# A change to a kernel

A Trainium2 kernel in raw Bass. Each change is traced through the code before it is run; then its result is given, and at the end why.

## The inputs

From the reference program:

~~~python
kernel_name = 'mk_macaron_d1_jaxref_r4_9d4e77'
~~~

The reference program's inputs, by name, type and shape:

~~~text
L0_attn_x: float32 [8, 512, 256]
L0_attn_weight: float32 [4096, 256]
L0_ffn_wqkv: float32 [2, 256, 1536]
L0_ffn_q_scale: float32 [2, 64]
L0_ffn_k_scale: float32 [2, 64]
L0_ffn_wo: float32 [2, 512, 256]
L0_ffn_ln_g: float32 [2, 256]
L0_ffn_ln_b: float32 [2, 256]
L0_ffn_w1: float32 [2, 256, 1364]
L0_ffn_b1: float32 [2, 1364]
L0_ffn_w2: float32 [2, 682, 256]
L0_ffn_b2: float32 [2, 256]
~~~

## The kernel

This version passes the check below. Parts that the changes do not touch are left out, as marked.

~~~python
from contextlib import ExitStack
import numpy as np
import concourse.bass as bass
from concourse import mybir
ALU = mybir.AluOpType
ACT = mybir.ActivationFunctionType
AX = mybir.AxisListType
F32 = mybir.dt.float32
F32R = mybir.dt.float32r
P = 128
B, N, D = 8, 512, 256
NT = N // P
KD = D // P
HEADS, DH = 8, 64
PAIRS = HEADS // 2
INNER = HEADS * DH
HID = int(D * 4 * 2 / 3)
FJ = HID // P
HR = HID - FJ * P
# ... lines 20 to 22 left out
LAYERS = 2
ROUNDS = LAYERS * B
UNITS = HEADS
GH = 16
GS = D // GH
GSCALE = float(GS) ** -0.5
MASKED = -1e37
SHIFTED = P - 16
PE_STEPS = ("S0 -a2 -g3 S1 -w0 -g4 S2 -a3 -w1 S3 T0 -w2 T1 -a4 S4 T2 A0 S5 A1 A2 S6 T3 -w3 S7 T4 A3 -w4 +z0 +z1 "
            "-g5 A4 T5 +q0 +k0 A5 T6 -w5 +k1 +q1 T7 W0 +q2 A6 W1 A7 W2 +Q0 W3 B +K0 +k2 +v0 +K1 +Q1 +k3 +q3 +v1 "
            "+Q2 +v2 +v3 n0 n1 +Q3 g0 a0 g1 +K2 a1 g2 +K3").split()
ACT_STEPS = ("-G2 -G3 E0 -u2 E1 i0 E2 i2 H0 -G4 -u3 H1 E3 i1 -u4 H2 E4 E5 H3 O0 E6 O1 H4 E7 +zh0 +zh1 -G5 H5 +sq0 "
             "-u5 +sk0 +sk1 H6 +sq1 O2 H7 f0 +sq2 O3 f1 +Kc0 +Qc0 +sk2 +sk3 +vh0 +sq3 +Qc1 +Qc2 +vh1 +vh2 +Kc1 nh0 "
             "nh1 G0 f2 u0 G1 +Qc3 +vh3 +Kc2 +Kc3 u1").split()
DVE_STEPS = ("-y0 c3 Y -y1 X0 -y2 X1 X2 R0 i0 -y3 R1 R2 L0 X3 i2 L1 -y4 X4 i1 L2 R3 X5 R4 X6 L3 P0 R5 X7 L4 P1 R6 "
             "+zl0 R7 +zl1 -y5 L5 +rq0 +rk0 +ss0 -F -e L6 +rk1 +ss1 P2 +rq1 L7 +c0 +c1 f0 P3 f1 +rq2 x l B +rk2 "
             "+ss2 r +rk3 +rq3 j0 j1 nl0 nl1 +ss3 +c2 f2").split()
POOL_STEPS = ("-ul1 -ul2 N0 N1 N2 N3 -ul3 N4 -ul4 N5 N6 N7 -ul5 +b0 +d0 +p0 +p1 +d1 +b1 +d2 +b2 s +d3 +b3 +p2 +p3 "
              "ul0").split()
PE_DRAIN = "-g3 -a2 -w0 -a3 -g4 -w1 -a4 -g5 -w2 -w3 -w4 -w5".split()
ACT_DRAIN = "-G2 -G3 -u2 -G4 -u3 -G5 -u4 -u5".split()
AHEAD_PE = {22: "+z0 +z1", 26: "+q0", 27: "+k0", 29: "+q1", 30: "+k1", 35: "+Q0", 36: "+q2", 37: "+K0", 38: "+k2",
            43: "+Q1", 44: "+q3", 45: "+K1", 46: "+k3", 51: "+v0", 52: "+Q2", 53: "+v1", 54: "+K2", 55: "+v2",
            56: "+Q3", 57: "+v3", 58: "+K3"}
AHEAD_ACT = {22: "+zh0 +zh1", 27: "+sq0", 28: "+sk0", 30: "+sq1", 31: "+sk1", 36: "+Qc0", 37: "+sq2", 38: "+Kc0",
             39: "+sk2", 44: "+Qc1", 45: "+sq3", 46: "+Kc1", 47: "+sk3", 52: "+vh0", 53: "+Qc2", 54: "+vh1",
             55: "+Kc2", 56: "+vh2", 57: "+Qc3", 58: "+vh3", 59: "+Kc3"}
AHEAD_DVE = {22: "+zl0 +zl1", 27: "+rq0", 28: "+rk0", 29: "+ss0", 30: "+rq1", 31: "+rk1", 32: "+ss1",
             34: "+c0", 36: "+c1", 37: "+rq2", 39: "+rk2", 40: "+ss2", 45: "+rq3", 47: "+rk3", 48: "+ss3",
             49: "+c2", 53: "+c3", 54: "+Y"}
AHEAD_POOL = {28: "+b0", 29: "+d0", 30: "+b1", 31: "+pq0", 32: "+pk0", 33: "+d1", 34: "+pq1", 35: "+pk1", 38: "+b2",
              40: "+d2", 41: "+pq2", 42: "+pk2", 46: "+b3", 48: "+d3", 49: "+pq3", 50: "+pk3"}
BEGUN_PE, BEGUN_ACT = {64: "S0", 66: "S1"}, {66: "E0", 68: "E1"}
# ... lines 56 to 61 stand in the diff
    for token in table:
        ahead = (token[0] == "+") - (token[0] == "-")
        if ahead > 0 and not nxt or ahead < 0 and not prev:
            continue
        name = token.lstrip("+-")
        kind = name.rstrip("0123456789")
        yield kind, int(name[len(kind):] or 0), n + ahead
def unit(u):
    pair, half = u // 2, u % 2
# ... lines 71 to 75 left out
def rotary_tables():
    f = np.float32
    half = np.arange(0, DH, 2, dtype=f)
# ... lines 79 to 83 left out
    power = (t - f(N // 2)) / f(P // 2)
# ... lines 85 to 93 left out
def build(nc, ctx, x, g_w, wqkv, q_scale, k_scale, wo, ln_g, ln_b, w1, b1, w2, b2, tables, out):
# ... lines 95 to 98 left out
    def need(eng, s, value):
        if isinstance(value, int) and value <= 0:
            return
        eng.wait_ge(s, value)
    def need_apart(eng, *waits):
        for s, v in waits:
            need(eng, s, v)
            eng.sem_inc(S["apart"], 1)
    def f32(ap):
# ... lines 108 to 113 stand in the diff
                ap[:, whole:whole + P].rearrange("p (c d) -> p c d", c=2)[:, :, 0:HR]]
    def w1_columns(ap):
        halves = ap.rearrange("p (c d) -> p c d", c=2)
        return [halves[:, :, 0:FJ * P], halves[:, :, FJ * P:HID]]
    def tokens(ap, row):
        if isinstance(row, int):
            return ap[row].rearrange("(t p) d -> p t d", p=P)
        return ap[bass.ds(row, 1)].rearrange("o (t p) d -> p (o t) d", p=P)
    ident = sb("ident", [P, P])
# ... lines 123 to 134 left out
    raw = probs[:].rearrange("p a b c -> p (a b c)")
    wbuf = [sb(f"wbuf{r}", [P, 3 * INNER]) for r in range(2)]
    gx = [sb(f"gx{r}", [P, NT, D]) for r in range(2)]
    gn = sb("gn", [P, NT, D])
# ... lines 139 to 145 left out
    rq = sb("rq", [P, 2, NT, HEADS])
# ... lines 147 to 169 left out
    sq = [squares[:, w, :] for w in range(2)]
# ... lines 171 to 182 left out
    G_CHUNKS = 8
# ... lines 184 to 187 left out
    gaT_ = [sb(f"gaT{r}", [P, N], F32R, glb_mem) for r in range(2)]
    flat_wo = [w_[:].rearrange("p k d -> p (k d)") for w_ in wo_s]
    flat_w1 = [w_[:].rearrange("p k d -> p (k d)") for w_ in w1_s]
    flat_w2 = [w_[:].rearrange("p k d -> p (k d)") for w_ in w2_s]
# ... lines 192 to 198 stand in the diff
    ge = sb("ge", [P, 4, N], c=glb_mem)
    ges = [sb(f"ge_{s}", [P, 4, N], F32R, glb_mem) for s in ("hi", "lo")]
    gz = sb("gz", [P, GH, NT], c=glb_mem)
    grz = sb("grz", [P, GH, NT], c=glb_mem)
    gout = gn
    glb_mem.close()
    psum = ctx.enter_context(nc.psum_tensor("psum", [P, 8, N], F32))
    RB = [psum[:, 0, :], psum[:, 1, :]]
    TB = [psum[:, 2, :], psum[:, 3, :]]
# ... lines 208 to 211 left out
    names = """apart consts x0_out x0_stats x0_var x0_rs x0_z stage
        w_in0 w_in1 w_hi w_lo w_small rope_ok bias_mm bias_ok
        x_in xmid_in x_stored shift_in xold_in
        pe_z pe_q pe_k pe_v pe_qt pe_kt pe_s pe_p pe_av pe_wo pe_n pe_g pe_a pe_w2
        act_z act_sq act_sk act_v act_qt act_kt act_exp act_p act_av act_n act_gate act_u
# ... lines 217 to 225 stand in the diff
        eng.drain().then_inc(S["stage"], 1)
        eng.wait_ge(S["stage"], 5 * (k + 1))
    block = ctx.enter_context(nc.Block())
    def rounds(eng, call, start, a_round, first, last):
        n0 = call * ROUNDS
# ... lines 231 to 233 left out
        a_round(n0, prev=False, load=2 * call)
# ... lines 235 to 259 left out
    G_STEPS = GH * NT
# ... lines 261 to 273 left out
    LAG_W = LAG_O + NT
    LAG_OUT = 5 - (NT - 1)
# ... lines 276 to 282 stand in the diff
    END_ST, END_VAR, END_POW, END_N = LAG_END, LAG_END + 1, LAG_END + 1, LAG_END + 3
    @block.sync
    def _(sp):
        for b in range(B):
            sp.dma_start(x_all[:, b * NT:(b + 1) * NT, :], tokens(x, b)).then_inc(S[f"x0_in{b}"], 16)
        def chunk(k, dst_src):
            if k >= 2:
                sp.wait_ge(S["w_lo"], k - 1)
            for dst, src in dst_src:
                sp.dma_start(dst, src).then_inc(S[f"w_in{k % 2}"], 16)
# ... lines 293 to 309 left out
        def w_vectors(stage):
# ... lines 311 to 314 left out
            for c in range(2):
                lo = HID * (1 - c)
                sp.dma_start(b1v[:, c, 0:FJ], b1[l, lo:lo + FJ * P].rearrange("(j p) -> p j", p=P)
                             ).then_inc(S["w_small"], 16)
                p0 = P // 2 * (1 - c)
# ... lines 320 to 336 left out
        def x_ahead(m, stored):
# ... lines 338 to 341 left out
            sp.dma_start(xnext[:], tokens(stream, m)).then_inc(S["x_in"], 16)
        def x_residual(m):
            need_apart(sp, (S["x_stored"], 16 * m))
            sp.dma_start(xmid[:], tokens(stream, m)).then_inc(S["xmid_in"], 16)
        def shift(m):
# ... lines 347 to 349 left out
            sp.dma_start(nrm[1:SHIFTED + 1, :, P:D], xmid[0:SHIFTED, :, P:D]).then_inc(S["shift_in"], 16)
            sp.dma_start(nrm[SHIFTED + 1:P, :, P:D], xmid[SHIFTED:P - 1, :, P:D]).then_inc(S["shift_in"], 16)
            sp.dma_start(nrm[0:1, 1:NT, P:D], xmid[P - 1:P, 0:NT - 1, P:D]).then_inc(S["shift_in"], 16)
        def x_old(m, call):
            need_apart(sp, (S["pe_n"], KD * (m + 1)))
            before_ = x if call == 0 else x_mid[1]
            sp.dma_start(nrm[:], tokens(before_, m - call * ROUNDS - B)).then_inc(S["xold_in"], 16)
        def keep(m, final, call):
            need_apart(sp, (S["dve_w2"], 2 * m + 2))
            if final:
                after = x_mid[0] if call == 0 else out
# ... lines 361 to 366 stand in the diff
        for call in range(2):
# ... lines 368 to 373 stand in the diff
                    w_qkv(switch)
                if load is not None:
                    if load % LAYERS:
                        w_o(load)
                    w_1(load, 0)
                if nxt:
                    x_ahead(n + 1, 16 * (n + 2 - B) if final or switch is not None or load is not None and load % LAYERS else None)
                if load is not None:
                    w_vectors(load)
                    w_1(load, 1)
                if prev:
                    keep(n - 1, final, call)
                x_residual(n)
                if load is not None:
# ... lines 388 to 398 stand in the diff
                if call == 1:
                    sp.wait_ge(S["x_stored"], 16 * (m + 1))
                stage_end(sp, 1 + call)
            rounds(sp, call, start, a_round, first, last)
            if call == 0:
                sp.sem_inc(S["g_out"], 1)
                for c in range(2, G_CHUNKS):
                    w_g(c)
                sp.wait_ge(S["x_stored"], 16 * ROUNDS)
                def store(b, r):
                    need_apart(sp, (S["g_acc"], NT * GH * (b + 1)))
                    sp.dma_start(tokens(x_mid[1], b), gx[r][:]).then_inc(S["g_sum"], 16)
# ... lines 411 to 419 stand in the diff
                            need_apart(sp, (S["g_sum"], 16 * b))
# ... lines 421 to 426 stand in the diff
                sp.wait_ge(S["g_out"], 16 * B + 1)
                sp.wait_ge(S["g_w"], GH * B)
    @block.gpsimd
    def _(pool):
# ... lines 431 to 445 left out
        for half in range(2):
            cols = slice(half * B * NT // 2, (half + 1) * B * NT // 2)
# ... lines 448 to 452 left out
        def some_steps(n, prev, nxt, only=None, part=slice(None), table=POOL_STEPS):
            for kind, i, m in steps(table, n, prev, nxt, only, part):
                if kind == "b":
                    pool.wait_ge(S["dve_rq"], NT * m + i + 1)
                    nc.gpsimd.tensor_tensor(m1[0][i % 2], m1[0][i % 2], m2[0], ALU.add).then_inc(S["pool_q"], 1)
                if kind == "d":
                    pool.wait_ge(S["dve_rk"], NT * m + i + 1)
                    nc.gpsimd.tensor_tensor(m1[1][i % 2], m1[1][i % 2], m2[1], ALU.add).then_inc(S["pool_k"], 1)
                if kind == "p":
                    pool.wait_ge(S["dve_ssq"], NT * m + i + 1)
                    need(pool, S["dve_scale"], m)
                    nc.gpsimd.tensor_tensor(rinv[:, i, :], ssq[:, i, :], minus_half[:], ALU.pow
                                            ).then_inc(S["pool_r"], 1)
                if kind in ("pq", "pk"):
                    cols = slice(0, HEADS) if kind == "pq" else slice(HEADS, 2 * HEADS)
                    pool.wait_ge(S["dve_ssq"], NT * m + i + 1)
                    need(pool, S["dve_scale"], m)
                    last = nc.gpsimd.tensor_tensor(rinv[:, i, cols], ssq[:, i, cols], minus_half[:, cols], ALU.pow)
                    if kind == "pk":
                        last.then_inc(S["pool_r"], 1)
                if kind == "N":
                    need_apart(pool, (S["dve_rz"], UNITS * m + i + 1))
                    heads, blocks = unit(i)
                    for side, h in enumerate(heads):
                        for b, t in enumerate(blocks):
                            a = P if t == 0 else 0
                            pu = probs[:, i % 3, 2 * side + b, a:]
                            last = nc.gpsimd.tensor_scalar(pu, pu, rz[:, h, t:t + 1], 1.0, ALU.mult, ALU.mult)
                    last.then_inc(S["pool_n"], 1)
# ... lines 482 to 487 stand in the diff
                    nc.gpsimd.tensor_tensor(hid[1][:, i % 2, :], hr, f32(hid[0][:, i % 2, :]), ALU.subtract
                                            ).then_inc(S["pool_u"], 1)
        def power(s_in, s_out, b):
            pool.wait_ge(S[s_in], b + 1)
            nc.gpsimd.tensor_tensor(grs[:], gve[:], minus_half[:, 0:NT], ALU.pow).then_inc(S[s_out], 1)
# ... lines 493 to 505 stand in the diff
                def sequence(b, r, which):
                    for k in g_steps(which, TAIL):
                        if k < G_STEPS:
                            pool.wait_ge(S["g_hi"], G_STEPS * b + k + 1)
                            if which != "first" or k >= 4:
                                pool.wait_ge(S["g_o"], KD * (G_STEPS * b + k - 3))
                            nc.gpsimd.tensor_tensor(ges[1][:, k % 4, :], ge[:, k % 4, :], f32(ges[0][:, k % 4, :]),
                                                    ALU.subtract).then_inc(S["g_lo"], 1)
# ... lines 514 to 524 left out
    def _(act):
        copy = nc.scalar.copy
# ... lines 527 to 567 left out
        def some_steps(n, prev, nxt, only=None, load=None, switch=None, layer=0, table=ACT_STEPS, part=slice(None),
                       home=home):
            for kind, i, m in steps(table, n, prev, nxt, only, part):
# ... lines 571 to 612 left out
                if kind == "nh":
# ... lines 614 to 616 left out
                    copy(nT[0][:, i, :], TB[i]).then_inc(S["act_n"], 1)
                if kind == "G":
                    p0, s = (0, P) if i < FJ else (P // 2, HR)
                    act.wait_ge(S["pe_g"], (FJ + 1) * m + i + 1)
                    if load is not None and m == n:
                        act.wait_ge(S["bias_ok"], load + 1)
                    need(act, S["pool_u"], (FJ + 1) * m + i - 1)
                    b1 = b1t[layer if load is None or m == n else 0]
                    nc.scalar.activation(gate[0:s, i % 2, :], UB[p0:p0 + s, :], ACT.Gelu,
                                         bias=b1[p0:p0 + s, 2 * i:2 * i + 1]).then_inc(S["act_gate"], 1)
                if kind == "u":
# ... lines 628 to 630 left out
                    copy(hid[0][:, i % 2, :], hr).then_inc(S["act_u"], 1)
                if kind == "i":
                    if i < KD and switch is not None:
                        w_qkv(switch, i)
                    if i == KD and load is not None and load % LAYERS:
# ... lines 636 to 665 stand in the diff
                def w_g(c):
                    split_hi(G_BASE + c, [(gw_[:, c, 0].rearrange("p k d -> p (k d)"),
# ... lines 668 to 679 stand in the diff
                            if which != "first" or k >= 4:
                                act.wait_ge(S["g_lo"], G_STEPS * b + k - 3)
                            nc.scalar.activation(ge[:, k % 4, :], RB[k % 2], ACT.Exp, scale=GSCALE,
                                                 accum_out=gz[:, h, t:t + 1]).then_inc(S["g_exp"], 1)
                        c, _, kk = back(b, r, which, k, LAG_OUT)
                        if kk is not None and kk % NT == NT - 1:
                            h = kk // NT
                            for half in range(KD):
                                act.wait_ge(S["g_o"], KD * (NT * (GH * c + h) + NT - 1) + half + 1)
                                need(act, S["g_w"], GH * c + h - 1)
                                copy(goT[h % 2][0][:, half, :], psum[:, 4 + half, :]).then_inc(S["g_ohi"], 1)
# ... lines 691 to 706 left out
    def _(dve):
        V = nc.vector
        H0 = B * NT // 2
        for half in range(2):
# ... lines 711 to 718 left out
            cols = slice(half * H0, (half + 1) * H0)
# ... lines 720 to 786 left out
        def some_steps(n, prev, nxt, only=None, load=None, switch=None, final=0, layer=0, part=slice(None),
                       table=DVE_STEPS, home=home):
            for kind, i, m in steps(table, n, prev, nxt, only, part):
# ... lines 790 to 859 left out
                if kind == "x":
                    dve.wait_ge(S["pe_wo"], PAIRS * (m + 1))
                    dve.wait_ge(S["xmid_in"], 16 * (m + 1))
                    for half in (1, 0):
                        cols = slice(half * P, (half + 1) * P)
# ... lines 865 to 886 left out
                if kind == "j":
                    if i == 0:
                        dve.wait_ge(S["pool_rs"], m + 1)
                    half = slice(i * P, (i + 1) * P)
# ... lines 891 to 898 left out
                if kind == "y":
# ... lines 900 to 905 left out
                    b1 = b1t[layer if load is None or m == n else 0]
# ... lines 907 to 928 left out
                if kind == "i":
# ... lines 930 to 933 left out
                    if i == KD and load is not None and load % LAYERS:
                        w_o(load)
                if kind == "f" and load is not None:
# ... lines 937 to 942 stand in the diff
            last.then_inc(S[s_st], 1)
            need_apart(dve, (S[s_st], b + 1))
            for t in range(NT):
                last = V.bn_aggr(gmv[:, t, :], gst[:, t, :])
            last.then_inc(S[s_mv], 1)
        def variance(b, s_mv, s_var):
            dve.wait_ge(S[s_mv], b + 1)
            V.tensor_scalar(gve[:], gmv[:, :, 1], EPS, None, ALU.add).then_inc(S[s_var], 1)
        def normalise(b, dst, src, s_rs, done):
            dve.wait_ge(S[s_rs], b + 1)
            for t in range(NT):
                last = V.tensor_scalar(dst[:, t, :], src[:, t, :], gmv[:, t, 0:1], grs[:, t:t + 1],
                                       ALU.subtract, ALU.mult)
            last.then_inc(S[done], 1)
        def y_lo(b, r):
# ... lines 958 to 978 stand in the diff
                    for pair in gaz:
# ... lines 980 to 999 stand in the diff
                def w_g(c):
                    g2 = [gw_[:, c, side].rearrange("p k d -> p (k d)") for side in range(2)]
                    split_lo(G_BASE + c, [(g2[1], g2[0], g_buf(c), None)])
                def sequence(b, r, which):
                    for k in g_steps(which, TAIL):
                        if k < G_STEPS:
                            dve.wait_ge(S["g_exp"], G_STEPS * b + k + 1)
# ... lines 1007 to 1018 stand in the diff
                            V.reciprocal(grz[:, h, :], gz[:, h, :]).then_inc(S["g_rz"], 1)
                            for half in range(KD):
                                dve.wait_ge(S["g_ohi"], KD * (GH * c + h) + half + 1)
                                V.tensor_tensor(goT[h % 2][1][:, half, :], psum[:, 4 + half, :],
                                                f32(goT[h % 2][0][:, half, :]), ALU.subtract).then_inc(S["g_olo"], 1)
                        c, q, kk = back(b, r, which, k, LAG_ADD)
                        if kk is not None and kk % NT == NT - 1:
                            h = kk // NT
                            dve.wait_ge(S["g_w"], GH * c + h + 1)
                            dve.wait_ge(S["g_rz"], GH * c + h + 1)
# ... lines 1029 to 1034 left out
                        if kk == G_STEPS - 1:
                            dve.wait_ge(S["g_acc"], NT * GH * (c + 1))
# ... lines 1037 to 1041 left out
                        if kk == G_STEPS - 1:
                            dve.wait_ge(S["g_out"], 16 * c + 1)
                            normalise(c, gout, gx[q], "g_rs2", "g_z")
                        if which != "last":
                            if k == NEXT_ST:
                                dve.wait_ge(S["g_in"], 16 * (b + 2))
                                statistics(b + 1, gx[1 - r], "g_st", "g_mv")
                            if k == NEXT_VAR:
                                variance(b + 1, "g_mv", "g_var")
                            if k == NEXT_N:
                                dve.wait_ge(S["g_out"], 16 * b + 1)
# ... lines 1053 to 1058 stand in the diff
                            w_rope(2)
                        if which == "last" and k in W_NEXT:
                            w_qkv(2, W_NEXT.index(k))
# ... lines 1062 to 1072 left out
        if kind in "qkv":
# ... lines 1074 to 1076 left out
        if kind in "Ww":
# ... lines 1078 to 1080 left out
    def bank_before(bank, kind, i, first_n, last_n, n=None):
# ... lines 1082 to 1084 left out
        at = [(k, j) for k, j, _ in line].index((kind, i))
        for back in range(1, 3 * len(line)):
            turns, place = divmod(at - back, len(line))
            k, j, ahead = line[place]
            behind = ahead + turns - line[at][2]
            if n is None or first_n <= n + behind <= last_n:
                return k, j, behind
        return None
    @block.tensor
    def _(pe):
        mm, turn = nc.tensor.matmul, nc.tensor.transpose
# ... lines 1096 to 1102 left out
        def bank_free(bank, kind, i, m, call):
            n0 = call * ROUNDS
# ... lines 1105 to 1107 left out
            k, j, behind = found
            read(k, j, m + behind, int(bank[-1] == "1"))
        def read(k, j, c, side):
            if k == "z":
                need(pe, S["dve_z"], KD * c + j + 1)
            if k == "q":
                need(pe, S["dve_rq"], NT * c + j + 1)
            if k == "k":
                need(pe, S["dve_rk"], NT * c + j + 1)
            if k == "v":
                need(pe, S["act_v"], NT * c + j + 1)
            if k == "Q":
                need(pe, S["act_qt"], NT * c + j + 1)
            if k == "K":
                need(pe, S["act_kt"], NT * c + j + 1)
            if k == "S":
                need(pe, S["dve_s"], 2 * (UNITS * c + j) + side + 1)
            if k == "T":
                need(pe, S[("act_p", "dve_p")[side]], UNITS * c + j + 1)
            if k == "n":
                need(pe, S["dve_nlo"], KD * c + j + 1)
            if k == "A":
                need(pe, S["dve_av"], PAIRS * c + j // 2 + 1)
            if k == "a" or k == "g" and j == FJ:
                need(pe, S["dve_hid"], (FJ + 1) * c + j + 1)
            if k == "g" and j < FJ:
                need(pe, S["act_gate"], (FJ + 1) * c + j + 1)
            if k == "W":
                need(pe, S["dve_wo"], 4 * c + 4)
            if k == "w":
                need(pe, S["dve_w2"], 2 * c + 2)
        def biases(stage):
# ... lines 1140 to 1144 left out
            for j in range(FJ + 1):
                s = P if j < FJ else HR
                for c in range(2):
                    lo = HID * (1 - c) + j * P
                    p0 = P // 2 * (1 - c) if j == FJ else 0
# ... lines 1150 to 1156 left out
        def some_steps(n, prev, nxt, call, only=None, load=None, switch=None, table=PE_STEPS, part=slice(None),
                       home=home, ahead=False):
            fresh_qkv, fresh_wo, fresh_w1, fresh_w2 = switch, load if load and load % LAYERS else None, load, load
            for kind, i, m in steps(table, n, prev, nxt, only, part):
# ... lines 1161 to 1163 left out
                if kind == "z":
                    pe.wait_ge(S["x_in"], 16 * (m + 1))
                    for t in range(NT):
                        last = turn(home("z", i)[:, t * P:(t + 1) * P], xnext[:, t, i * P:(i + 1) * P], ident[:])
                    last.then_inc(S["pe_z"], 1)
                if kind in "qkv":
                    w = "qkv".index(kind)
                    if fresh_qkv is not None:
                        weights_done(pe, w_base(fresh_qkv) + KD)
                        fresh_qkv = None
                    if w == 2 and i == 0 and load is not None and not ahead:
                        pe.wait_ge(S["bias_ok"], load + 1)
                    for kt in range(KD):
# ... lines 1177 to 1217 left out
                if kind == "A":
                    heads, blocks = unit(i)
                    p, cols = i // 2, turned_columns(blocks[0])
# ... lines 1221 to 1224 left out
                    for j in sorted({j for j, _ in cols}):
                        at = [k for k, (j_, _) in enumerate(cols) if j_ == j]
# ... lines 1227 to 1248 left out
                if kind in "ga":
# ... lines 1250 to 1254 left out
                    for kt in range(KD):
                        if i == 0:
                            pe.wait_ge(S["dve_nlo"], KD * m + kt + 1)
                        lo = (i if c else FJ + i) * P
# ... lines 1259 to 1270 left out
                                     i == 0 and t % 2 == 0, i == FJ, skip_group_check=True)
                    last.then_inc(S["pe_w2"], 1)
# ... lines 1273 to 1287 stand in the diff
            def a_round(n, prev=True, nxt=True, load=None, switch=None, final=0, layer=0, call=call):
                some_steps(n, prev, nxt, call, None, load, switch, left(PE_STEPS, BEGUN_PE, load))
# ... lines 1290 to 1304 stand in the diff
                        at = AHEAD_ORDER.index(token[1:])
                        if at >= 2:
                            read(AHEAD_ORDER[at - 2][0], int(AHEAD_ORDER[at - 2][1:]), ROUNDS, 0)
# ... lines 1308 to 1327 stand in the diff
                               start=True, stop=True).then_inc(S["g_s"], 1)
                        c, q, kk = back(b, r, which, k, LAG_O)
                        if kk is not None:
                            h, t = kk // NT, kk % NT
                            pe.wait_ge(S["g_lo"], G_STEPS * c + kk + 1)
                            for half in range(KD):
                                if t == 0:
                                    need(pe, S["g_olo"], KD * (GH * c + h - 1) + half + 1)
                                three(psum[:, 4 + half, :], [y[:, t, half * P:(half + 1) * P] for y in gy[q]],
                                      [e[:, kk % 4, :] for e in ges], t == 0, t == NT - 1).then_inc(S["g_o"], 1)
                        c, _, kk = back(b, r, which, k, LAG_W)
                        if kk is not None and kk % NT == NT - 1:
# ... lines 1340 to 1343 left out
                            for half in range(KD):
                                pe.wait_ge(S["g_olo"], KD * (GH * c + h) + half + 1)
# ... lines 1346 to 1355 left out
                            some_steps(ROUNDS, False, True, 1, table=BEGUN_PE[k].split(), ahead=BEGUN_PE[k] == "S0")
# ... lines 1357 to 1368 left out
        args.append(nc.dram_tensor(name, a.shape, mybir.dt.from_np(a.dtype), kind="ExternalInput").ap())
# ... lines 1370 to 1375 left out
~~~

## The check

Each version is built for the chip and then run in the instruction-level simulator with its race detector on. The run must end, and the outputs must be finite and agree with the reference within bounds. A version can fail by a data race, a semaphore race, a deadlock, NaN or inf, wrong values, a read of memory that it has not written, or a refusal by the build. The simulator fills memory that was never written with NaN and refuses most reads of bytes that still belong to an earlier tile.

## Change 1, to the kernel above

~~~diff
--- before.py
+++ after.py
@@ -56,6 +56,11 @@
 BEGUN_DVE, BEGUN_POOL = {65: "X0", 67: "X1", 69: "R0", 71: "X2 R1"}, {69: "N0", 72: "N1"}
 HEAD_DVE = {0: "Y c3"}
 AHEAD_ORDER = " ".join(AHEAD_PE.values()).replace("+", "").split()
+PREP_DVE = {"L4": "gs", "R7": "gn", "L7": "gl gv"}
+PREP_ACT = {"H7": "gh"}
+PREP_POOL = {"N6": "gp"}
+def with_prep(table, prep):
+    return [name for token in table for name in [token, *prep.get(token, "").split()]]
 def steps(table, n, prev, nxt, only=None, part=slice(None)):
     if only is not None:
         table = [token for token in table if (token[0] == "+") - (token[0] == "-") == only][part]
@@ -108,6 +113,7 @@
         return ap.bitcast(F32)
     stream = nc.dram_tensor("stream", (2 * ROUNDS, N, D), F32, kind="Internal").ap()
     x_mid = nc.dram_tensor("x_mid", (2, B, N, D), F32, kind="Internal").ap()
+    y_turned = nc.dram_tensor("y_turned", (2, 2, 3 * GS, GH // 2, N), F32, kind="Internal").ap()
     def w1_parts(ap):
         whole = 2 * FJ * P
         return [ap[:, 0:whole].rearrange("p (c d) -> p c d", c=2),
@@ -192,7 +198,8 @@
     gy = [[y_[:] for y_ in gy0], [w_[:, 0:NT * D].rearrange("p (t d) -> p t d", d=D) for w_ in flat_w2]]
     goT = [[w_[:, r * KD * N:(r + 1) * KD * N].rearrange("p (c n) -> p c n", n=N) for w_ in flat_w1]
            for r in range(2)]
-    ga = raw[:, 0:2 * NT * GH * GS].rearrange("p (s t h c g) -> p s t h c g", s=2, t=NT, h=GH // 4, c=4)
+    SQ = 32
+    y_blocks = raw[:, 0:2 * NT * D].rearrange("p (s f t c) -> p s f t c", s=2, f=D // SQ, t=NT)
     gaT = [t_[:] for t_ in gaT_]
     gaz = [[w_[:, side * N:(side + 1) * N] for side in range(2)] for w_ in flat_wo]
     half_rows = [slice(side * P // 2, (side + 1) * P // 2) for side in range(2)]
@@ -217,9 +224,11 @@
         dve_z dve_rq dve_rk dve_sum dve_ssq dve_k dve_scale dve_s dve_nb dve_rz dve_p dve_av dve_wo
         dve_st dve_mv dve_var dve_n dve_nlo dve_hid dve_old dve_w2
         pool_r pool_q pool_k pool_n pool_rs pool_u
-        g_zero g_in g_sum g_out g_st g_mv g_var g_rs g_y g_yhi g_ylo g_pack g_t g_tc g_s g_exp g_hi g_lo g_o g_ohi g_olo
+        g_zero g_in g_sum g_out g_st g_mv g_var g_rs g_y g_yhi g_ylo g_turn g_kept g_row0 g_row1 g_s g_exp g_hi g_lo g_o g_ohi g_olo
         g_rz g_w g_acc g_st2 g_mv2 g_var2 g_rs2 g_z""".split() + [f"x0_in{b}" for b in range(B)]
     S = {n: sem(n) for n in names}
+    def prepared(table, prep, call, nxt):
+        return with_prep(table, prep) if call == 0 and not nxt else table
     def left(table, begun, load):
         return [t for t in table if load != LAYERS or t not in " ".join(begun.values()).split()]
     def stage_end(eng, k):
@@ -276,7 +285,7 @@
     LAG_ADD = 11 - (NT - 1)
     LAG_END = LAG_ADD + 1
     TAIL = LAG_END + 4
-    NEXT_ST, NEXT_VAR, NEXT_POW, NEXT_N, NEXT_HI, NEXT_LO = 24, 26, 26, 28, 30, 32
+    NEXT_ST, NEXT_VAR, NEXT_POW, NEXT_N, NEXT_HI, NEXT_LO, NEXT_TURN = 24, 26, 26, 28, 30, 32, 34
     W_G, W_NEXT, W_NEXT_ROPE, W_NEXT_O = 3, (10, 14), 8, G_STEPS
     def ahead_home(kind, i):
         return TB[AHEAD_ORDER.index(f"{kind}{i}") % 2]
@@ -361,6 +370,25 @@
                 sp.dma_start(tokens(after, m - call * ROUNDS - B), xmid[:]).then_inc(S["x_stored"], 16)
             else:
                 sp.dma_start(tokens(stream, m + B), xmid[:]).then_inc(S["x_stored"], 16)
+        KEPT, ROWS = 16 * 3 * 2 * NT, 16 * 8
+        def y_keep(b, r):
+            need_apart(sp, (S["g_turn"], b + 1))
+            for slot, part in enumerate((0, 1, 0)):
+                for q in range(P // SQ):
+                    for odd in range(2):
+                        at = q * SQ + odd * GS
+                        kept = y_turned[r, odd, slot * GS:(slot + 1) * GS].rearrange("g f (t q c) -> g (f t) q c", t=NT, c=SQ)
+                        sp.dma_start(kept[:, :, q, :], y_blocks[at:at + GS, part].rearrange("p f t c -> p (f t) c")
+                                     ).then_inc(S["g_kept"], 16)
+        def rows_in(b, r, pp):
+            need_apart(sp, (S["g_kept"], KEPT * (b + 1)), (S["g_s"], G_STEPS * b + 8 * (pp - 1)))
+            for side in range(2):
+                both = y_turned[r, side, :, pp, :]
+                for at, first_row in ((gaz[pp % 2][side], 0), (gaT[pp % 2], GS)):
+                    for half in range(2):
+                        lo = side * P // 2 + half * 2 * GS
+                        src = both[half * first_row:half * first_row + 2 * GS, :]
+                        sp.dma_start(f32(at[lo:lo + 2 * GS, :]), src).then_inc(S[f"g_row{pp % 2}"], 16)
         def w_g(c):
             chunk(G_BASE + c, [(g_buf(c).rearrange("p (k d) -> p k d", d=D),
                                 g_w[c * G_COLS * P:(c + 1) * G_COLS * P, :].rearrange("(k p) d -> p k d", p=P))])
@@ -368,6 +396,10 @@
             def first(n, call=call):
                 x_ahead(n, None)
             def a_round(n, prev=True, nxt=True, load=None, switch=None, final=0, layer=0, call=call):
+                if call == 0 and not nxt:
+                    need_apart(sp, (S["x_stored"], 16 * (B + 2)))
+                    for b in range(2):
+                        sp.dma_start(gx[b][:], tokens(x_mid[0], b)).then_inc(S["g_in"], 16)
                 if prev and final:
                     x_old(n - 1, call)
                 if switch is not None:
@@ -388,11 +420,12 @@
                     w_2(load)
                 shift(n)
             def last(m, final, call=call):
+                if call == 0:
+                    y_keep(0, 0)
                 x_old(m, call)
                 if call == 0:
-                    need_apart(sp, (S["x_stored"], 16 * (B + 2)))
-                    for b in range(2):
-                        sp.dma_start(gx[b][:], tokens(x_mid[0], b)).then_inc(S["g_in"], 16)
+                    sp.wait_ge(S["pe_wo"], PAIRS * ROUNDS)
+                    rows_in(0, 0, 0)
                     for c in range(2):
                         w_g(c)
                 keep(m, True, call)
@@ -411,9 +444,11 @@
                     need_apart(sp, (S["g_z"], b + 1))
                     sp.dma_start(tokens(stream, b + ROUNDS), gout[:]).then_inc(S["g_out"], 16)
                 def sequence(b, r, which):
+                    rows_in(b, r, 1)
                     if which == "last":
                         x_ahead(ROUNDS, None)
                         w_qkv(2)
+                    rows_in(b, r, 2)
                     if which != "first":
                         store(b - 1, 1 - r)
                         if which != "last":
@@ -421,6 +456,14 @@
                             sp.dma_start(gx[1 - r][:], tokens(x_mid[0], b + 1)).then_inc(S["g_in"], 16)
                         else:
                             w_o(2)
+                    for pp in range(3, 6):
+                        rows_in(b, r, pp)
+                    if which != "last":
+                        y_keep(b + 1, 1 - r)
+                    for pp in range(6, 8):
+                        rows_in(b, r, pp)
+                    if which != "last":
+                        rows_in(b + 1, 1 - r, 0)
                 sequences(sp, sequence)
                 store(B - 1, 1)
                 sp.wait_ge(S["g_sum"], 16 * B)
@@ -482,6 +525,8 @@
                 if kind == "s":
                     pool.wait_ge(S["dve_var"], m + 1)
                     nc.gpsimd.tensor_tensor(rs[:], ve[:], minus_half[:, 0:NT], ALU.pow).then_inc(S["pool_rs"], 1)
+                if kind == "gp":
+                    power("g_var", "g_rs", 0)
                 if kind == "ul":
                     hr = gate[:, i % 2, :] if i < FJ else hid_r[:]
                     pool.wait_ge(S["act_u"], (FJ + 1) * m + i + 1)
@@ -493,13 +538,10 @@
         for call in range(2):
             def first(n):
                 some_steps(n - 1, False, True, 1)
-            def a_round(n, prev=True, nxt=True, load=None, switch=None, final=0, layer=0):
-                some_steps(n, prev, nxt, table=left(POOL_STEPS, BEGUN_POOL, load))
+            def a_round(n, prev=True, nxt=True, load=None, switch=None, final=0, layer=0, call=call):
+                some_steps(n, prev, nxt, table=prepared(left(POOL_STEPS, BEGUN_POOL, load), PREP_POOL, call, nxt))
             def last(m, final, call=call):
-                some_steps(m + 1, True, False, -1, slice(0, 1))
-                if call == 0:
-                    power("g_var", "g_rs", 0)
-                some_steps(m + 1, True, False, -1, slice(1, None))
+                some_steps(m + 1, True, False, -1)
                 stage_end(pool, 1 + call)
             rounds(pool, call, start, a_round, first, last)
             if call == 0:
@@ -636,30 +678,21 @@
                         w_o(load)
                 if kind == "f" and load is not None:
                     w_f(load, i)
+                if kind == "gh":
+                    y_hi(0, 0)
         def y_hi(b, r):
             act.wait_ge(S["g_y"], b + 1)
             need(act, S["g_o"], KD * G_STEPS * (b - 1))
             copy(gy[r][0].rearrange("p t d -> p (t d)"), gn[:].rearrange("p t d -> p (t d)")
                  ).then_inc(S["g_yhi"], 1)
-        def turned(b, pp):
-            act.wait_ge(S["g_t"], GH * b + 2 * pp + 1)
-            need(act, S["g_s"], G_STEPS * b + 8 * (pp - 1))
-            copy(gaz[pp % 2][0][half_rows[0], :], TB[0][half_rows[0], :])
-            copy(gaz[pp % 2][1][half_rows[1], :], TB[0][half_rows[1], :]).then_inc(S["g_tc"], 1)
-            act.wait_ge(S["g_t"], GH * b + 2 * pp + 2)
-            copy(gaT[pp % 2], TB[1]).then_inc(S["g_tc"], 1)
         for call in range(2):
             def first(n):
                 some_steps(n - 1, False, True, 1)
-            def a_round(n, prev=True, nxt=True, load=None, switch=None, final=0, layer=0):
-                some_steps(n, prev, nxt, None, load, switch, layer, left(ACT_STEPS, BEGUN_ACT, load))
+            def a_round(n, prev=True, nxt=True, load=None, switch=None, final=0, layer=0, call=call):
+                some_steps(n, prev, nxt, None, load, switch, layer,
+                           prepared(left(ACT_STEPS, BEGUN_ACT, load), PREP_ACT, call, nxt))
             def last(m, final, call=call):
-                some_steps(m + 1, True, False, -1, layer=1, table=ACT_DRAIN, part=slice(0, 4))
-                if call == 0:
-                    y_hi(0, 0)
-                some_steps(m + 1, True, False, -1, layer=1, table=ACT_DRAIN, part=slice(4, None))
-                if call == 0:
-                    turned(0, 0)
+                some_steps(m + 1, True, False, -1, layer=1, table=ACT_DRAIN)
                 stage_end(act, 1 + call)
             rounds(act, call, start, a_round, first, last)
             if call == 0:
@@ -668,12 +701,6 @@
                                            g_buf(c), None)])
                 def sequence(b, r, which):
                     for k in g_steps(which, TAIL):
-                        if k % 8 == 2 and k < G_STEPS:
-                            pp = k // 8 + 1
-                            if pp < GH // 2:
-                                turned(b, pp)
-                            elif which != "last":
-                                turned(b + 1, 0)
                         if k < G_STEPS:
                             h, t = k // NT, k % NT
                             act.wait_ge(S["g_s"], G_STEPS * b + k + 1)
@@ -937,6 +964,16 @@
                     w_f(load, i)
                 if kind == "B" and load is not None:
                     biases(load)
+                if kind == "gs":
+                    dve.wait_ge(S["g_in"], 16 * 2)
+                    statistics(0, gx[0], "g_st", "g_mv")
+                    variance(0, "g_mv", "g_var")
+                if kind == "gn":
+                    normalise(0, gn, gx[0], "g_rs", "g_y")
+                if kind == "gl":
+                    y_lo(0, 0)
+                if kind == "gv":
+                    y_turn(0, 0)
         def statistics(b, src, s_st, s_mv):
             for t in range(NT):
                 last = V.bn_stats(gst[:, t, :], src[:, t, :])
@@ -958,21 +995,19 @@
             dve.wait_ge(S["g_yhi"], b + 1)
             V.tensor_tensor(gy[r][1].rearrange("p t d -> p (t d)"), gn[:].rearrange("p t d -> p (t d)"),
                             f32(gy[r][0].rearrange("p t d -> p (t d)")), ALU.subtract).then_inc(S["g_ylo"], 1)
-        def pack(b, r, quarter):
+        def y_turn(b, r):
             dve.wait_ge(S["g_ylo"], b + 1)
-            need(dve, S["g_t"], GH * b + 4 * quarter)
-            cols = slice(quarter * 4 * GS, (quarter + 1) * 4 * GS)
-            for side, parts in enumerate(((0, 1, 0, 1), (0, 0, 1, 1))):
-                for c, part in enumerate(parts):
-                    last = V.tensor_copy(ga[:, side, :, :, c, :],
-                                         f32(gy[r][part][:, :, cols]).rearrange("p t (h g) -> p t h g", g=GS))
-            last.then_inc(S["g_pack"], 1)
+            need(dve, S["g_kept"], 16 * 3 * 2 * NT * b)
+            for part in range(2):
+                last = V.transpose(y_blocks[:, part].rearrange("p f t c -> p t f c"),
+                                   f32(gy[r][part]).rearrange("p t (f c) -> p t f c", c=SQ))
+            last.then_inc(S["g_turn"], 1)
         for call in range(2):
             def first(n):
                 some_steps(n - 1, False, True, 1)
-            def a_round(n, prev=True, nxt=True, load=None, switch=None, final=0, layer=0):
+            def a_round(n, prev=True, nxt=True, load=None, switch=None, final=0, layer=0, call=call):
                 some_steps(n, prev, nxt, None, load, switch, final, layer,
-                           table=left(DVE_STEPS, {**BEGUN_DVE, **HEAD_DVE}, load))
+                           table=prepared(left(DVE_STEPS, {**BEGUN_DVE, **HEAD_DVE}, load), PREP_DVE, call, nxt))
             def last(m, final, call=call):
                 some_steps(m + 1, True, False, -1, final=final, layer=1, part=slice(0, 2))
                 if call == 0:
@@ -980,20 +1015,7 @@
                         V.memset(f32(pair[0][half_rows[1], :]), 0.0)
                         zeroed = V.memset(f32(pair[1][half_rows[0], :]), 0.0)
                     zeroed.then_inc(S["g_zero"], 1)
-                    dve.wait_ge(S["g_in"], 16 * 2)
-                    statistics(0, gx[0], "g_st", "g_mv")
-                    variance(0, "g_mv", "g_var")
-                some_steps(m + 1, True, False, -1, final=final, layer=1, part=slice(2, 3))
-                if call == 0:
-                    normalise(0, gn, gx[0], "g_rs", "g_y")
-                some_steps(m + 1, True, False, -1, final=final, layer=1, part=slice(3, 5))
-                if call == 0:
-                    y_lo(0, 0)
-                some_steps(m + 1, True, False, -1, final=final, layer=1, part=slice(5, 6))
-                if call == 0:
-                    dve.wait_ge(S["pe_p"], 2 * UNITS * ROUNDS)
-                    pack(0, 0, 0)
-                some_steps(m + 1, True, False, -1, final=final, layer=1, part=slice(6, None))
+                some_steps(m + 1, True, False, -1, final=final, layer=1, part=slice(2, None))
                 stage_end(dve, 1 + call)
             rounds(dve, call, start, a_round, first, last)
             if call == 0:
@@ -1007,12 +1029,6 @@
                             if which != "first" or k >= 4:
                                 dve.wait_ge(S["g_o"], KD * (G_STEPS * b + k - 3))
                             V.tensor_copy(ges[0][:, k % 4, :], ge[:, k % 4, :]).then_inc(S["g_hi"], 1)
-                        if k % 16 == 4 and k < G_STEPS:
-                            quarter = k // 16 + 1
-                            if quarter < 4:
-                                pack(b, r, quarter)
-                            elif which != "last":
-                                pack(b + 1, 1 - r, 0)
                         c, _, kk = back(b, r, which, k, LAG_OUT)
                         if kk is not None and kk % NT == NT - 1:
                             h = kk // NT
@@ -1053,6 +1069,8 @@
                                 normalise(b + 1, gn, gx[1 - r], "g_rs", "g_y")
                             if k == NEXT_LO:
                                 y_lo(b + 1, 1 - r)
+                            if k == NEXT_TURN:
+                                y_turn(b + 1, 1 - r)
                         if which == "first" and k % 8 == W_G:
                             w_g(k // 8)
                         if which == "last" and k == W_NEXT_ROPE:
@@ -1273,15 +1291,8 @@
                 if kind == "B" and load is not None:
                     biases(load)
             return fresh_w1, fresh_w2
-        def turn_pair(b, pp):
-            pe.wait_ge(S["g_pack"], 4 * b + pp // 2 + 1)
-            for side in range(2):
-                need(pe, S["g_tc"], GH * b + 2 * (pp - 1) + side + 1)
-                for t in range(NT):
-                    last = turn(TB[side][:, t * P:(t + 1) * P],
-                                ga[:, side, t, 2 * (pp % 2):2 * (pp % 2) + 2].rearrange("p h c g -> p (h c g)"),
-                                ident[:])
-                last.then_inc(S["g_t"], 1)
+        def rows_ready(b, pp):
+            pe.wait_ge(S[f"g_row{pp % 2}"], 16 * 8 * (GH // 4 * b + pp // 2 + 1))
         for call in range(2):
             def first(n, call=call):
                 some_steps(n - 1, False, True, call, 1)
@@ -1290,15 +1301,11 @@
                 if load is not None:
                     weights_done(pe, w_base(load) + W_A + W_F)
             def last(m, final, call=call):
-                some_steps(m + 1, True, False, call, -1, table=PE_DRAIN, part=slice(0, -1))
-                if call == 0:
-                    turn_pair(0, 0)
-                some_steps(m + 1, True, False, call, -1, table=PE_DRAIN, part=slice(-1, None))
+                some_steps(m + 1, True, False, call, -1, table=PE_DRAIN)
                 stage_end(pe, 1 + call)
             rounds(pe, call, start, a_round, first, last)
             if call == 0:
                 def ahead(b, k):
-                    pe.wait_ge(S["g_tc"], GH * b + 2 * min((k - 1) // 8 + 2, GH // 2))
                     if k == 27:
                         weights_done(pe, w_base(2) + KD)
                     for token in AHEAD_PE[k].split():
@@ -1308,20 +1315,10 @@
                         some_steps(ROUNDS - 1, False, True, 1, table=[token], home=ahead_home, ahead=True)
                 def sequence(b, r, which):
                     for k in g_steps(which, TAIL):
-                        if k % 8 == 1 and k < G_STEPS:
-                            pp = k // 8 + 1
-                            if which == "last" and pp < GH // 2:
-                                done = " ".join(AHEAD_PE[j] for j in AHEAD_PE if j < k).replace("+", "").split()
-                                for name in done[-2:]:
-                                    read(name[0], int(name[1:]), ROUNDS, 0)
-                            if pp < GH // 2:
-                                turn_pair(b, pp)
-                            elif which != "last":
-                                turn_pair(b + 1, 0)
                         if k < G_STEPS:
                             h, t = k // NT, k % NT
                             if k % 8 == 0:
-                                pe.wait_ge(S["g_tc"], GH * b + 2 * (h // 2) + 2)
+                                rows_ready(b, h // 2)
                             if which != "first" or k >= 2:
                                 pe.wait_ge(S["g_exp"], G_STEPS * b + k - 1)
                             mm(RB[k % 2], gaz[(h // 2) % 2][h % 2][:, t * P:(t + 1) * P], gaT[(h // 2) % 2],
~~~

### Trace

1. The diff, hunk by hunk.
 - Tables: PREP_DVE, PREP_ACT, PREP_POOL and `with_prep` insert tokens gs, gn, gl, gv, gh, gp.
 - DRAM `y_turned` (2, 2, 48, 8, 512) is new.
 - `ga` in `raw` becomes `y_blocks` [P, 2, 8, 4, 32].
 - Semaphores: g_pack, g_t, g_tc go; g_turn, g_kept, g_row0, g_row1 come. `prepared` picks the table for call 0 with nxt false.
 - NEXT_TURN = 34.
 - sync: `y_keep`, `rows_in`; gx loads move to the last round; `last` and `sequence` gain these calls.
 - Pool: `power` moves behind N6.
 - ACT: `turned` goes, `y_hi(0, 0)` moves behind H7.
 - DVE: `pack` becomes `y_turn`; the first normalisation moves into the last round.
 - PE: `turn_pair` becomes `rows_ready`; banks TB[0], TB[1] lose the turns.

2. Layout of the turn. `V.transpose` works on 32x32 blocks. Partition q*32 + odd*16 + g of `y_blocks[:, part]` then holds channel f*32 + odd*16 + g for tokens t*128 + q*32 + c, which is head 2f + odd. `y_keep` writes it to `y_turned[r, odd, slot*16 + g, f, (t q c)]`, shape [16, 32, 32] on both sides. The columns used are 2*8*4*32 = 2048, the same as the old `ga`. The indices agree.

3. Are the four hi/lo products still formed? Slots are (0, 1, 0) = hi, lo, hi. For gaz, `first_row` 0 gives hi, lo, hi, lo. For gaT, `first_row` 16 gives rows 0:32 = hi, lo and rows 16:48 = lo, hi. The products are hi·hi, lo·lo, hi·lo, lo·hi: all four, in another order. Values close here. DMA goes through `f32(...)` on both sides, so there is no cast.

4. Counts. `y_keep`: 3*4*2 = 24 DMAs, 384; KEPT = 16*3*2*4 = 384. `rows_in`: 2*2*2 = 8 DMAs, 128; `rows_ready` waits 128*(4b + pp//2 + 1): 128 at b=0 for pp=0 and pp=1, 512 for pp=6, 4096 at b=7 for pp=7. These agree. `rows_in(b, pp)` waits g_s >= 64b + 8(pp-1), the end of pair pp-2, which frees slot pp%2, and PE has passed the previous wait on that g_row. No semaphore race there.

5. Last-round order. DVE: L4 then gs, R7 then gn (needs g_rs), L7 then gl (needs g_yhi) and gv. Pool gp follows N6, which waits on R6, ahead of R7; gp itself needs g_var from behind L4. ACT gh follows H7 and needs g_y from behind R7; H7 follows T7, whose N7 comes after gp. PE's -w5 ahead of T7 needs -y5, which follows gn. No cycle appears.

6. Could `y_turn` overwrite probabilities still being turned? The explicit wait on `pe_p` is gone. The DVE reaches gv after L7, and g_yhi comes from ACT after H7. The L and H bodies are left out, but `read` names act_p and dve_p as the two side consumers of T, so both sides of T7 lie behind this point. What `gy0` and `gaT` overlay is left out as well; no verdict rests on it.

7. The gx load waits x_stored >= 16*10. `x_residual(14)` already waited 16*14 on the same queue, so it passes at once. The zeroed halves of gaz are disjoint from the DMA rows, and `stage_end` orders the memsets before the sequences.

8. Now the sync stream between `last` and the first sequence, since PE operands now arrive by this queue. After `rounds`, unchanged lines stand: `for c in range(2, G_CHUNKS): w_g(c)` with G_CHUNKS = 8, then `sp.wait_ge(S["x_stored"], 16 * ROUNDS)`, and only afterwards `sequences(sp, sequence)`. Of the pairs and the weight chunks, `last` has issued only `rows_in(0, 0, 0)` and w_g(0), w_g(1). `rows_in(0, 0, 1)` is the first line of `sequence`, so it follows w_g(2) to w_g(7).

9. Do those loads wait on progress in the first sequence? `chunk(k, ...)` has `sp.wait_ge(S["w_lo"], k - 1)`, so chunk G_BASE + c waits until chunk G_BASE + c - 2 has been split. On the DVE the splits are `if which == "first" and k % 8 == W_G: w_g(k // 8)` with W_G = 3: w_g(0) at k=3, w_g(1) at k=11, w_g(5) at k=43. `split_lo`'s body is left out; its name and the chunk wait show the release counted by w_lo.

10. By hand. PE k=0: `rows_ready(0, 0)` passes with g_row0 = 128. Steps 0 to 7 run. DVE at k=3 splits chunk 0, so the sync queue passes w_g(2). Then w_g(3) waits for chunk 1, split at DVE k=11. PE at k=8 executes `rows_ready(0, 1)`: `pe.wait_ge(S["g_row1"], 16 * 8 * 1)`, which needs `rows_in(0, 0, 1)`.

11. Can DVE reach k=11 without it? At k=8 it executes `dve.wait_ge(S["g_exp"], G_STEPS * b + k + 1)` = 9. ACT gives the ninth g_exp only after `act.wait_ge(S["g_s"], ...)` of 9, which PE gives at step 8, behind `rows_ready(0, 1)`. So PE waits on sync, sync waits on w_lo, DVE waits on ACT, and ACT waits on PE.

12. Is there another issuer of pair 1? `rows_in` is called only on sync: in `last` with pp = 0, and in `sequence`. Before the change, pair 1 was made by PE `turn_pair` and ACT `turned`, with no sync dependency; the weight loop could then safely trail the sequence. The removed path is what kept the loop harmless.

13. Later places, briefly. `y_keep(b+1)` follows `rows_in(b, 5)` and needs DVE k=34, while pair 6 is needed at k=48: no cycle. `store(b-1)` needs the g_acc of early steps, ahead of pair 3 at k=24. In the last sequence, w_qkv(2) is released by earlier chunks. `y_turned[1-r]` is rewritten only after g_s >= 64b + 32, past all reads for b-1.

14. Weighing. The arithmetic, layout and counts hold. The unseen overlays are only possible hazards. The cycle of steps 8 to 11 is met on every schedule at step 8 of batch 0: g_row1 stays at 0 and w_lo stays one short for w_g(3). The forecast is a hang.

Verdict before the run: it deadlocks (chance of passing: 4 in 100).

### Result

The version deadlocked.

~~~text
DeadlockException: Deadlock detected!
simulate(): machine quiescent with 5 timeline(s) still parked — deadlock:
  Core 0: ACT waits for PE, PE waits for SP, SP waits for DVE, DVE waits for ACT.
  The program has branches, so an instruction said to be still to come may never run.
  Core 0: ACT is stuck at I-6126 (EventSemaphore, just before kernel.py:709): g_s (Sem189) is 8 and must be >= 9. PE I-22990 (Matmult, kernel.py:1324) would add 1, but comes 1 instruction after I-22989, where PE is stuck; 247 more instructions would add to it.
  Core 0: PE is stuck at I-22989 (EventSemaphore, just before kernel.py:1324): g_row1 (Sem188) is 0 and must be >= 128. SP I-415 (DMACopy, kernel.py:391) would add 16, but comes 7 instructions after I-402, where SP is stuck; 127 more instructions would add to it.
  Core 0: SP is stuck at I-402 (DMACopy, kernel.py:301): w_lo (Sem111) is 13 and must be >= 14. DVE I-12738 (TensorTensor, kernel.py:752) would add 1, but comes 16 instructions after I-12715, where DVE is stuck; 18 more instructions would add to it.
  Core 0: DVE is stuck at I-12715 (EventSemaphore, just before kernel.py:1031): g_exp (Sem190) is 8 and must be >= 9. ACT I-6127 (Activation, kernel.py:709) would add 1, but comes 1 instruction after I-6126, where ACT is stuck; 247 more instructions would add to it.
  Core 0: PL is stuck at I-2153 (EventSemaphore, just before kernel.py:554): g_hi (Sem191) is 8 and must be >= 9. DVE I-12716 (TensorCopy, kernel.py:1031) would add 1, but comes 1 instruction after I-12715, where DVE is stuck; 247 more instructions would add to it.
~~~

## Trying a fix

Steps 8 to 11 found this cycle. The message matches them: PE lacks `g_row1` (0 of 128), SP sits at `w_lo` 13 of 14 in the weight loop, DVE lacks `g_exp` (8 of 9), and ACT lacks `g_s` (8 of 9). The loads must be interleaved with the pairs.

~~~diff
--- before.py
+++ after.py
@@ -436,6 +436,8 @@
             if call == 0:
                 sp.sem_inc(S["g_out"], 1)
-                for c in range(2, G_CHUNKS):
-                    w_g(c)
+                def pair_in(b, r, pp, which):
+                    rows_in(b, r, pp)
+                    if which == "first" and pp + 1 < G_CHUNKS:
+                        w_g(pp + 1)
                 sp.wait_ge(S["x_stored"], 16 * ROUNDS)
                 def store(b, r):
@@ -445,9 +447,9 @@
                     sp.dma_start(tokens(stream, b + ROUNDS), gout[:]).then_inc(S["g_out"], 16)
                 def sequence(b, r, which):
-                    rows_in(b, r, 1)
+                    pair_in(b, r, 1, which)
                     if which == "last":
                         x_ahead(ROUNDS, None)
                         w_qkv(2)
-                    rows_in(b, r, 2)
+                    pair_in(b, r, 2, which)
                     if which != "first":
                         store(b - 1, 1 - r)
@@ -458,9 +460,9 @@
                             w_o(2)
                     for pp in range(3, 6):
-                        rows_in(b, r, pp)
+                        pair_in(b, r, pp, which)
                     if which != "last":
                         y_keep(b + 1, 1 - r)
                     for pp in range(6, 8):
-                        rows_in(b, r, pp)
+                        pair_in(b, r, pp, which)
                     if which != "last":
                         rows_in(b + 1, 1 - r, 0)
~~~

Pair pp is issued before `w_g(pp + 1)`, which waits for the split at k = 8(pp - 1) + 3. Pair pp + 1 is needed only at k = 8(pp + 1), so the queue moves on in time. All six chunks, 2 to 7, are still issued once and in order. The left-out bodies of `sequences`, `x_ahead` and `w_o`, and a race in later batches that the hang hid, are the remaining risk. Chance of passing: 82 in 100.

The patched version passed the check.

The pass confirms that interleaving the loads with the pairs removes the deadlock, and that no later fault fails this check; the patched version was not run on a chip. It cures the order and keeps all six loads and the DMA path. Each moved load waits for a split later than the g_s count its preceding pair awaits. The edits were not tested one by one.

## Why change 1 failed

A queue's blocking wait also holds back every DMA behind it, so a load ahead of an operand DMA must not wait for a loop step that needs that operand. The rule comes from the order of sync's code. Before the change, PE's `turn_pair` and ACT's `turned` made the pairs without this queue, so the loop could wait there harmlessly.

A chip would hang too (not run): the queue's blocking waits come from the code, and the Trainium skill's page on debugging hangs names unsatisfiable semaphore waits as a usual cause.

The trace in hindsight. Steps 8 to 11 decided it, and the message confirms each link.

One step is false in a detail. Step 3 says "DMA goes through `f32(...)` on both sides", but the only `f32` on a new DMA of the turned data is on the destination in `rows_in`; `y_turned` is declared F32, and `y_keep` uses no `f32` at all.

One step is incomplete. Step 13 says "`store(b-1)` needs the g_acc of early steps, ahead of pair 3 at k=24". `store` also waits `(S["g_z"], b + 1)`, given by the closing normalisation, so g_acc alone is not the whole condition.

Steps 5 and 6 rested partly on omitted step bodies, step 6 left the omitted overlays open, and step 9 took the w_lo count from `split_lo`'s name; the message settles the last, with w_lo short by one behind a DVE TensorTensor. The deadlock hid the later batches; the patched version ran through them and passed, so the check finds no fault in the overlays or in the reuse of `y_turned`.

To carry over. When operands of a loop move to DMAs on a queue that already carries throttled loads, trace that queue in order: no wait ahead of the new DMA may depend, directly or through other engines, on a loop step that needs this DMA.
